# A change to a kernel

A Trainium2 kernel in Tile for eight cores. Each change is traced through the code before it is run; then its result is given, and at the end why.

## The inputs

From the reference program:

~~~python
kernel_name = 'mk_seq_postln_d1_jaxref_r4_942cfd'
~~~

The reference program's inputs, by name, type and shape, before any split over the cores:

~~~text
L0_attn_x: bfloat16 [4, 2048, 256]
L0_attn_sin: bfloat16 [1369, 16]
L0_attn_cos: bfloat16 [1369, 16]
L0_attn_w_qkv: bfloat16 [256, 768]
L0_attn_b_qkv: bfloat16 [768]
L0_attn_w_proj: bfloat16 [256, 256]
L0_attn_b_proj: bfloat16 [256]
L0_ffn_w_gate: bfloat16 [704, 256]
L0_ffn_w_up: bfloat16 [704, 256]
L0_ffn_w_down: bfloat16 [256, 704]
~~~

## The kernel

This version passes the check below.

~~~python
import concourse.bass as bass
import concourse.tile as tile
from concourse import mybir
from concourse.masks import make_identity
F32 = mybir.dt.float32
BF16 = mybir.dt.bfloat16
I32 = mybir.dt.int32
ALU = mybir.AluOpType
ACTF = mybir.ActivationFunctionType
AX = mybir.AxisListType
N_TOK, C, H, DH = 2048, 256, 16, 16
N_ROPE = 1369
PREFIX = N_TOK - N_ROPE
OWN = N_TOK // 2
INTER = 704
GROUP = [list(range(8))]
ALL = ("core_a", "core_b", "hbm")
def input_shard_spec():
    return {
        "L0_attn_x": (("core_a", "core_b"), None, None),
        "L0_ffn_w_gate": (ALL, None),
        "L0_ffn_w_up": (ALL, None),
        "L0_ffn_w_down": (ALL, None),
    }
def kernel(tc, ins, outs):
    nc = tc.nc
    x = ins["L0_attn_x"]
    cos, sin = ins["L0_attn_cos"], ins["L0_attn_sin"]
    w_qkv, b_qkv = ins["L0_attn_w_qkv"], ins["L0_attn_b_qkv"]
    w_proj, b_proj = ins["L0_attn_w_proj"], ins["L0_attn_b_proj"]
    w_gate, w_up, w_down = ins["L0_ffn_w_gate"], ins["L0_ffn_w_up"], ins["L0_ffn_w_down"]
    out = outs[0]
    V, S, G, T, SY = nc.vector, nc.scalar, nc.gpsimd, nc.tensor, nc.sync
    from contextlib import ExitStack
    with ExitStack() as es:
        pool = lambda **k: es.enter_context(tc.tile_pool(**k))
        cst = pool(name="cst", bufs=1)
        dram = pool(name="dram", bufs=1, space=bass.MemoryType.DRAM)
        wk = pool(name="wk", bufs=3)
        pP = pool(name="pP", bufs=15)
        psS = es.enter_context(tc.psum_pool(name="psS", bufs=3))
        psO = es.enter_context(tc.psum_pool(name="psO", bufs=1))
        psM = es.enter_context(tc.psum_pool(name="psM", bufs=1))
        pid = SY.partition_id()
        half = pid % 2
        vpid = V.partition_id()
        vhalf = vpid % 2
        es.enter_context(tc.manual_schedule())
        csn = cst.tile([128, 2, 16, DH], BF16, name="csn")
        p0, j0 = PREFIX // 16, PREFIX % 16
        for i in range(2):
            V.memset(csn[0 : p0 + 1, i], 1.0 - i)
        xn = cst.tile([128, 16, C], BF16, name="xn")
        xv = x[0, :, :].rearrange("(p j) c -> p j c", j=16)
        wqkv = cst.tile([128, 2, 3 * C], BF16, name="wqkv")
        wv_ = w_qkv[:, :].rearrange("(c p) n -> p c n", p=128)
        bqkv = cst.tile([1, 3 * C], BF16, name="bqkv")
        bv_bc = cst.tile([128, C], BF16, name="bv_bc")
        bp_bc = cst.tile([128, C], BF16, name="bp_bc")
        wp = cst.tile([128, 2, C], BF16, name="wp")
        wgu = cst.tile([88, 2, C], BF16, name="wgu")
        wd = cst.tile([32, INTER], BF16, name="wd")
        for i, src in ((0, cos), (1, sin)):
            S.dma_start(
                out=csn[p0 + 1 : 128, i],
                in_=src[16 - j0 : N_ROPE, :].rearrange("(p j) d -> p j d", j=16),
            )
        for i, src in ((0, cos), (1, sin)):
            S.dma_start(out=csn[p0 : p0 + 1, i, j0:16, :], in_=src[0 : 16 - j0, :].unsqueeze(0))
        S.dma_start(out=wqkv[:, :, 0 : 2 * C], in_=wv_[:, :, 0 : 2 * C])
        for q in range(4):
            hf = half if q < 2 else (1 - half)
            SY.dma_start(
                out=xn[:, q * 4 : q * 4 + 4, :],
                in_=xv[:, bass.ds(hf * 8 + (q % 2) * 4, 4), :],
            )
            if q == 0:
                SY.dma_start(out=bqkv[:], in_=b_qkv[:].unsqueeze(0))
        S.dma_start(out=wqkv[:, :, 2 * C : 3 * C], in_=wv_[:, :, 2 * C : 3 * C])
        SY.dma_start(out=bv_bc[:], in_=b_qkv[2 * C : 3 * C].partition_broadcast(128))
        SY.dma_start(out=bp_bc[:], in_=b_proj[:].partition_broadcast(128))
        SY.dma_start(out=wp[:], in_=w_proj[:, :].rearrange("(c p) n -> p c n", p=128))
        SY.dma_start(out=wgu[:, 0, :], in_=w_gate[:, :])
        SY.dma_start(out=wgu[:, 1, :], in_=w_up[:, :])
        SY.dma_start(out=wd[:], in_=w_down[:, :])
        ident = cst.tile([128, 128], BF16, name="ident")
        make_identity(nc, ident[:])
        identf = cst.tile([128, 128], F32, name="identf")
        one1 = cst.tile([1, 1], BF16, name="one1")
        G.memset(one1[:], 1.0)
        warm = cst.tile([1, 1], F32, name="warm")
        S.activation(warm[:], one1[:], ACTF.Exp)
        mhalf = cst.tile([128, 8], F32, name="mhalf")
        xT = [cst.tile([128, 2, 512], BF16, name=f"xT{i}") for i in range(4)]
        Tt = [cst.tile([128, 512], BF16, name=f"Tt{i}") for i in range(4)]
        KT = [[cst.tile([128, 512], BF16, name=f"KT{h}_{i}") for i in range(4)] for h in range(4)]
        QT = [[cst.tile([128, 512], BF16, name=f"QT{h}_{i}") for i in range(2)] for h in range(4)]
        vA = [cst.tile([128, 4, H, 32], BF16, name=f"vA{i}") for i in range(4)]
        tn = [cst.tile([128, 4, 4, 2, DH], BF16, name=f"tn{i}") for i in range(4)]
        bx = cst.tile([128, 8, C], F32, name="bx")
        bias_row = cst.tile([1, 2, H, 32], BF16, name="bias_row")
        wQK = [cst.tile([128, 2, H, 32], BF16, name=f"wqk{i}") for i in range(2)]
        bqk = cst.tile([128, 8], F32, name="bqk")
        def spread(eng, dst, src):
            eng.tensor_copy(dst[..., 0:16], src)
            eng.tensor_scalar(out=dst[..., 16:24], in0=src[..., 8:16], scalar1=-1.0, scalar2=0.0, op0=ALU.mult, op1=ALU.add)
            eng.tensor_copy(dst[..., 24:32], src[..., 0:8])
        for i in range(2):
            b_ = bqkv[:, i * C : (i + 1) * C].rearrange("p (h d) -> p h d", d=DH)
            d_ = bias_row[:, i]
            G.tensor_copy(d_[:, :, 0:16], b_)
            G.tensor_scalar(out=d_[:, :, 16:24], in0=b_[:, :, 8:16], scalar1=-1.0, scalar2=0.0, op0=ALU.mult, op1=ALU.add)
            G.tensor_copy(d_[:, :, 24:32], b_[:, :, 0:8])
        G.tensor_copy(identf[:], ident[:])
        G.memset(mhalf[:], -0.5)
        for k in range(4):
            G.memset(vA[k][:, :, :, 16:32], 0.0)
            G.memset(vA[k][:, :, :, 16:17], 1.0)
        def w_prep(i, hs):
            for c in range(2):
                src = wqkv[:, c, i * C : (i + 1) * C].rearrange("p (h d) -> p h d", d=DH)[:, hs]
                d_ = wQK[i][:, c, hs]
                V.tensor_copy(d_[:, :, 0:16], src)
                V.tensor_scalar(out=d_[:, :, 16:24], in0=src[:, :, 8:16], scalar1=-1.0, scalar2=None, op0=ALU.mult)
                V.tensor_copy(d_[:, :, 24:32], src[:, :, 0:8])
        dup = cst.tile([128, 4, 2, DH], BF16, name="dup")
        idv = ident[:].rearrange("p (g e d) -> p g e d", g=4, e=2)
        for e in range(2):
            V.tensor_tensor(out=dup[:, :, e, :], in0=idv[:, :, 0, :], in1=idv[:, :, 1, :], op=ALU.add)
        def psum(slot, shape, dt, name):
            if slot == "S":
                return psS.tile(shape, dt, name=name, tag="S")
            return psM.tile(shape, dt, name=name, tag="M")
        def tn_build(pc):
            hf = vhalf if pc < 2 else (1 - vhalf)
            for i in range(2):
                V.tensor_copy(
                    tn[pc][:, :, :, i, :],
                    csn[:, i, bass.ds(hf * 8 + (pc % 2) * 4, 4), :].unsqueeze(2).to_broadcast([128, 4, 4, DH]),
                )
        def do_T(pc, eng, slot="S"):
            ps = psum(slot, [128, 4, 128], BF16, "tps")
            for j in range(4):
                T.transpose(ps[:, j, :], tn[pc][:, j].rearrange("p g i d -> p (g i d)"), ident[:])
            f = S.copy if eng == "S" else V.tensor_copy
            f(Tt[pc][:], ps[:].rearrange("p j t -> p (j t)"))
        def do_xT(pc, eng, slot="S"):
            ps = psum(slot, [128, 2, 4, 128], BF16, "xps")
            for j in range(4):
                for c in range(2):
                    T.transpose(ps[:, c, j, :], xn[:, pc * 4 + j, c * 128 : c * 128 + 128], ident[:])
            f = S.copy if eng == "S" else V.tensor_copy
            f(xT[pc][:], ps[:].rearrange("p c j t -> p c (j t)"))
        def qk_mm(i, hg, pc, slot):
            ps = psum(slot, [128, 512], F32, "qkps")
            for c in range(2):
                T.matmul(
                    ps[:], lhsT=wQK[i][:, c, hg * 4 : hg * 4 + 4, :].rearrange("p h e -> p (h e)"),
                    rhs=xT[pc][:, c, :], start=(c == 0), stop=(c == 1),
                )
            return ps
        def do_K(hg, pc, slot="M"):
            k_evac(hg, pc, qk_mm(1, hg, pc, slot))
        def k_evac(hg, pc, ps):
            V.scalar_tensor_tensor(
                out=KT[hg][pc][:], in0=ps[:], scalar=bqk[:, 4 + hg : 5 + hg], in1=Tt[pc][:], op0=ALU.add, op1=ALU.mult
            )
        def gen_Q(hg, pc, slot="M", eng="V"):
            yield ("M", 0)
            ps = qk_mm(0, hg, pc, slot)
            yield ("E", us(512))
            qq = wk.tile([128, 512], BF16, name="qq", tag="qq")
            V.scalar_tensor_tensor(
                out=qq[:], in0=ps[:], scalar=bqk[:, hg : hg + 1], in1=Tt[pc][:], op0=ALU.add, op1=ALU.mult
            )
            yield ("M", 0)
            ps2 = psum(slot, [128, 512], F32, "qdps")
            T.matmul(ps2[:], lhsT=dup[:].rearrange("p g e d -> p (g e d)"), rhs=qq[:], start=True, stop=True)
            yield ("E", us(512))
            (S.copy if eng == "S" else V.tensor_copy)(QT[hg][pc][:], ps2[:])
        def do_TX(pc):
            ps0 = psM.tile([128, 512], BF16, name="tps", tag="M")
            ps1 = psO.tile([128, 1024], BF16, name="xps", tag="O")
            for j in range(4):
                T.transpose(ps0[:, j * 128 : j * 128 + 128], tn[pc][:, j].rearrange("p g i d -> p (g i d)"), ident[:])
            for j in range(4):
                for c in range(2):
                    o = (c * 4 + j) * 128
                    T.transpose(ps1[:, o : o + 128], xn[:, pc * 4 + j, c * 128 : c * 128 + 128], ident[:])
            V.tensor_copy(Tt[pc][:], ps0[:])
            V.tensor_copy(xT[pc][:], ps1[:].rearrange("p (c t) -> p c t", c=2))
        def do_V4(pc):
            ps = psS.tile([128, 4, C], F32, name="vps", tag="S")
            for j in range(4):
                for c in range(2):
                    T.matmul(
                        ps[:, j], lhsT=xT[pc][:, c, j * 128 : j * 128 + 128],
                        rhs=wqkv[:, c, 2 * C : 3 * C], start=(c == 0), stop=(c == 1),
                    )
            V.tensor_tensor(
                out=vA[pc][:, :, :, 0:16], in0=ps[:].rearrange("p j (h d) -> p j h d", d=DH),
                in1=bv_bc[:].rearrange("p (h d) -> p h d", d=DH).unsqueeze(1).to_broadcast([128, 4, H, DH]), op=ALU.add,
            )
        us = lambda n: (70 + n) / 960.0
        def gen_quant(src, dst, P, nb, tg, half_scale=False, over=False):
            n = nb * 16
            yield ("D", us(n) + 0.4)
            am = wk.tile([P, nb], F32, name="am" + tg, tag="am" + tg)
            sc = wk.tile([P, nb], F32, name="sc" + tg, tag="sc" + tg)
            rc = wk.tile([P, nb], F32, name="rc" + tg, tag="rc" + tg)
            v = src if over else wk.tile([P, nb, 16], F32, name="v" + tg, tag="v" + tg)[:]
            m = wk.tile([P, nb, 16], F32, name="m" + tg, tag="m" + tg)
            bc = lambda t: t[:].unsqueeze(2).to_broadcast([P, nb, 16])
            V.tensor_reduce(out=am[:], in_=src, axis=AX.X, op=ALU.max, apply_absolute_value=True)
            V.tensor_scalar(out=sc[:], in0=am[:], scalar1=(1.0 / 6.0) * (1 + 4e-7), scalar2=1e-12, op0=ALU.mult, op1=ALU.max)
            V.reciprocal(rc[:], sc[:])
            yield ("D", us(n))
            V.tensor_tensor(out=v, in0=src, in1=bc(rc), op=ALU.mult)
            yield ("D", us(n / 2))
            V.tensor_scalar(out=m[:].bitcast(I32), in0=v.bitcast(I32), scalar1=0x7F800000, scalar2=None, op0=ALU.bitwise_and)
            yield ("D", us(n / 2))
            V.tensor_scalar(out=m[:], in0=m[:], scalar1=1.0, scalar2=1.5 * 2.0**22, op0=ALU.max, op1=ALU.mult)
            yield ("D", us(n))
            V.tensor_tensor(out=v, in0=v, in1=m[:], op=ALU.add)
            yield ("D", us(n))
            V.tensor_tensor(out=v, in0=v, in1=m[:], op=ALU.subtract)
            yield ("D", us(n))
            V.scalar_tensor_tensor(out=dst, in0=v, scalar=0.5 if half_scale else 1.0, in1=bc(sc), op0=ALU.mult, op1=ALU.mult)
        blk = lambda ap: ap.rearrange("p (b e) -> p b e", e=16)
        mine = cst.tile([128, 544], BF16, name="mine")
        every = cst.tile([128, 8, 544], BF16, name="every")
        DB = [(0, 128), (128, 256), (256, 352), (352, 480), (480, 608), (608, 704)]
        def gen_weights():
            gq = cst.tile([88, 2, C], BF16, name="gq")
            dq = cst.tile([32, INTER], BF16, name="dq")
            for i in range(2):
                yield from gen_quant(blk(wgu[:, i, :]), blk(gq[:, i, :]), 88, 16, "x", half_scale=(i == 1))
            wdf = wk.tile([32, INTER], F32, name="h", tag="h")
            G.tensor_copy(wdf[:], wd[:])
            yield from gen_quant(blk(wdf[:]), blk(dq[:]), 32, 44, "h", over=True)
            yield ("M", 0)
            ps = psM.tile([128, 544], BF16, name="wps", tag="M")
            for i in range(2):
                for c in range(2):
                    T.transpose(ps[:, (i * 2 + c) * 88 : (i * 2 + c + 1) * 88], gq[:, i, c * 128 : c * 128 + 128], ident[0:88, 0:88])
            for c, (a, b) in enumerate(DB):
                T.transpose(ps[0 : b - a, 352 + c * 32 : 384 + c * 32], dq[:, a:b], ident[0:32, 0:32])
            yield ("E", 1.2)
            V.memset(mine[96:128, :], 0.0)
            V.tensor_copy(mine[:, 0:352], ps[:, 0:352])
            for c, (a, b) in enumerate(DB):
                V.tensor_copy(mine[0 : b - a, 352 + c * 32 : 384 + c * 32], ps[0 : b - a, 352 + c * 32 : 384 + c * 32])
            with tc.collective(replica_groups=GROUP, shared_outs=[every[:]], sems=1) as cc:
                (recv,) = cc.sems
                cc.remote_dma_broadcast_einops(every[:], mine[:], remote_sem=recv, repeat="R p f -> S p R f")
                cc.wait_inc(recv, 16, acquire=[every[:]])
        CH = [(0, 256), (256, 256), (512, 128), (640, 128), (768, 128), (896, 128)]
        order = [(0, 0), (1, 0), (0, 1), (0, 2), (0, 3), (1, 1), (1, 2), (1, 3)] + [(ci, hg) for ci in (2, 3, 4, 5) for hg in range(4)]
        steps = []
        for n, (ci, hg) in enumerate(order):
            q0, Q = CH[ci]
            KS = 512 // Q
            for ktg in range(16 // KS):
                for pr in range(2):
                    steps.append((ci, q0, Q, hg, ktg * KS, KS, pr))
        NP = len(steps) // 2
        rsum = cst.tile([128, OWN // 128, H], F32, name="rsum")
        sts, Ps, ops, onat = {}, {}, {}, {}
        def emit_S(i, defer=False):
            if i >= len(steps):
                return
            ci, q0, Q, hg, kt0, KS, pr = steps[i]
            for b in act + list(bg):
                if isinstance(b, Bg) and b.next and b.key in ((hg, "K"), (hg, "Q", q0 // 512)):
                    flush_m()
                    b.run()
            s = sts.get(i)
            if s is None:
                s = sts[i] = psS.tile([128, 2, 512], F32, name="sT", tag="S")
            qc = q0 % 512
            mms = []
            for k in range(KS):
                for gi in range(2):
                    r = 32 * (2 * pr + gi)
                    kt = kt0 + k
                    mms.append(lambda gi=gi, k=k, r=r, kt=kt: T.matmul(
                        s[:, gi, k * Q : (k + 1) * Q],
                        lhsT=KT[hg][kt // 4][r : r + 32, (kt % 4) * 128 : (kt % 4) * 128 + 128],
                        rhs=QT[hg][q0 // 512][r : r + 32, qc : qc + Q], start=True, stop=True,
                    ))
            if defer:
                return mms
            for f in mms:
                f()
        def busy(i, hg):
            if i >= len(steps):
                return
            s = sts[i] = psS.tile([128, 2, 512], F32, name="sT", tag="S")
            for a, n in DUM:
                T.matmul(s[:, a, 0:n], lhsT=KT[hg][0][:, 0:128], rhs=KT[hg][0][:, 0:n], start=True, stop=True)
        def emit_pair(i):
            a = emit_S(i, True) or []
            b = emit_S(i + 1, True) or []
            while a or b:
                for l in (a, b):
                    for f in l[:2]:
                        f()
                    del l[:2]
        def emit_E(i):
            p = pP.tile([128, 2, 512], BF16, name="pT", tag="P")
            S.activation(p[:], sts.pop(i)[:], ACTF.Exp, scale=0.25)
            Ps[i] = p
        def emit_PV(g):
            ci, q0, Q, hg, kt0, KS, _ = steps[2 * g]
            if kt0 == 0:
                if "oT" not in ops:
                    ops["oT"] = psO.tile([128, 2, 256], F32, name="oT", tag="O")
                ops[ci, hg] = ops["oT"][:, order.index((ci, hg)) % 2]
            o = ops[ci, hg]
            for k in range(KS):
                for pr in range(2):
                    p = Ps[2 * g + pr]
                    for gi in range(2):
                        h4 = 2 * pr + gi
                        kt = kt0 + k
                        T.matmul(
                            o[32 * h4 : 32 * h4 + 32, 0:Q], lhsT=vA[kt // 4][:, kt % 4, hg * 4 + h4, :],
                            rhs=p[:, gi, k * Q : (k + 1) * Q], start=(kt == 0), stop=(kt == 15),
                        )
            del Ps[2 * g], Ps[2 * g + 1]
            return kt0 + KS == 16
        def mtile(shape, dt, name):
            if tail_mode:
                return psS.tile(shape, dt, name=name, tag="S")
            return psM.tile(shape, dt, name=name, tag="M")
        def gen_finish_hg(ci, hg):
            q0, Q = CH[ci]
            nt = Q // 128
            o = ops.pop((ci, hg))
            if hg == 0:
                onat[ci] = wk.tile([128, nt, C], BF16, name="onat", tag="onat", bufs=4)
            yield ("D", us(Q))
            osb = wk.tile([128, Q], F32, name="osb", tag="osb")
            V.tensor_copy(osb[:], o[:, 0:Q])
            yield ("M", 0)
            ps = mtile([128, nt, 4, 32], F32, "onps")
            for t in range(nt):
                T.transpose(ps[:, t].rearrange("p g e -> p (g e)"), osb[:, t * 128 : t * 128 + 128], identf[:])
            yield ("E", 0.5)
            rc = rsum[:, q0 // 128 : q0 // 128 + nt, hg * 4 : hg * 4 + 4]
            V.reciprocal(rc, ps[:, :, :, 16])
            V.tensor_tensor(
                out=onat[ci][:, :, hg * 64 : hg * 64 + 64].rearrange("p t (g d) -> p t g d", d=DH),
                in0=ps[:, :, :, 0:16], in1=rc.unsqueeze(3).to_broadcast([128, nt, 4, DH]), op=ALU.mult,
            )
        tail_mode = []
        obs, left = {}, {}
        def gen_ln(src, dst, tg):
            yield ("D", us(256) + 0.3)
            st6 = wk.tile([128, 6], F32, name="st6" + tg, tag="st6" + tg)
            mv = wk.tile([128, 2], F32, name="mv" + tg, tag="mv" + tg)
            rs = wk.tile([128, 1], F32, name="rs" + tg, tag="rs" + tg)
            V.bn_stats(st6[:], src)
            V.bn_aggr(mv[:], st6[:])
            V.tensor_scalar(out=rs[:], in0=mv[:, 1:2], scalar1=1e-5, scalar2=None, op0=ALU.add)
            G.tensor_tensor(out=rs[:], in0=rs[:], in1=mhalf[:, 0:1], op=ALU.pow)
            yield ("L", 0.9)
            yield ("D", us(256))
            V.tensor_scalar(out=dst, in0=src, scalar1=mv[:, 0:1], scalar2=rs[:], op0=ALU.subtract, op1=ALU.mult)
        def send_out(ci):
            q0, Q = CH[ci]
            nt, j = Q // 128, q0 // 128
            every_o = wk.tile([128, 8, nt, C], BF16, name="every_o", tag="every_o", bufs=1)
            with tc.collective(replica_groups=GROUP, shared_outs=[every_o[:]], sems=1) as cc:
                (recv,) = cc.sems
                cc.remote_dma_broadcast_einops(
                    every_o[:].rearrange("p r t c -> p r (t c)"), obs[ci][:].rearrange("p t c -> p (t c)"),
                    remote_sem=recv, repeat="R p f -> S p R f",
                )
                cc.wait_inc(recv, 16, acquire=[every_o[:]])
            dst = out[:, :, :].rearrange("b (p h j) c -> p b h j c", h=2, p=128)
            last = ci == len(CH) - 1
            for r in range(8):
                e = S if last and r % 2 else SY
                e.dma_start(out=dst[:, r // 2, r % 2, j : j + nt, :], in_=every_o[:, r])
        def gen_ffn(ci, t, split=None):
            q0, Q = CH[ci]
            nt, j = Q // 128, q0 // 128 + t
            if t == 0:
                obs[ci] = wk.tile([128, nt, C], BF16, name="ob", tag="ob", bufs=3)
                left[ci] = nt
            yield ("M", 0)
            on = onat[ci]
            ps = mtile([128, 2, 128], BF16, "otps")
            for c in range(2):
                T.transpose(ps[:, c, :], on[:, t, c * 128 : c * 128 + 128], ident[:])
            yield ("E", us(128))
            oTb = wk.tile([128, 2, 128], BF16, name="oTb", tag="oTb")
            V.tensor_copy(oTb[:], ps[:])
            yield ("M", 0)
            yp = mtile([128, C], F32, "yp")
            for c in range(2):
                T.matmul(yp[:], lhsT=oTb[:, c, :], rhs=wp[:, c, :], start=(c == 0), stop=(c == 1))
            yield ("E", us(256))
            y = wk.tile([128, C], F32, name="y", tag="y")
            V.tensor_tensor(out=y[:], in0=yp[:], in1=bx[:, j, :], op=ALU.add)
            x1 = wk.tile([128, C], F32, name="x1", tag="x1")
            yield from gen_ln(y[:], x1[:], "a")
            xq = wk.tile([128, C], BF16, name="xq", tag="xq")
            yield from gen_quant(blk(x1[:]), blk(xq[:]), 128, 16, "x")
            yield ("M", 0)
            ps = mtile([128, 2, 128], BF16, "xqps")
            for c in range(2):
                T.transpose(ps[:, c, :], xq[:, c * 128 : c * 128 + 128], ident[:])
            yield ("E", us(128))
            xqT = wk.tile([128, 2, 128], BF16, name="xqT", tag="xqT")
            V.tensor_copy(xqT[:], ps[:])
            h = wk.tile([128, INTER], F32, name="h", tag="h")
            hq = wk.tile([128, INTER], BF16, name="hq", tag="hq")
            hqT = wk.tile([128, 6, 128], BF16, name="hqT", tag="hqT")
            if split is not None:
                y2 = psM.tile([128, C], F32, name="y2", tag="M")
                for s in range(2):
                    split(gen_half(s, xqT, h, hq, hqT, y2))
            for s in range(4 if split is None else 0):
                yield ("M", 0.6)
                gu = mtile([128, 2, 256], F32, "gu")
                for i in range(2):
                    for c in range(2):
                        o = (i * 2 + c) * 88
                        T.matmul(
                            gu[:, i, 0:176], lhsT=xqT[:, c, :], rhs=every[:, 2 * s : 2 * s + 2, o : o + 88],
                            start=(c == 0), stop=(c == 1),
                        )
                yield ("T", 0.2)
                th = wk.tile([128, 176], F32, name="thq", tag="thq", bufs=2)
                S.activation(th[:], gu[:, 0, 0:176], ACTF.Tanh, scale=0.5)
                yield ("E", 0.65)
                V.scalar_tensor_tensor(out=th[:], in0=th[:], scalar=1.0, in1=gu[:, 0, 0:176], op0=ALU.add, op1=ALU.mult)
                V.tensor_tensor(out=h[:, s * 176 : s * 176 + 176], in0=th[:], in1=gu[:, 1, 0:176], op=ALU.mult)
            yield ("W", 0)
            if split is None:
                yield from gen_down(h, hq, hqT)
                yield ("M", 0)
                y2 = mtile([128, C], F32, "y2")
                for c in range(6):
                    mm_down(y2, hqT, c)
                yield ("E", us(256))
            else:
                yield ("D", us(256))
            z = wk.tile([128, C], F32, name="z", tag="y")
            V.tensor_tensor(out=z[:], in0=y2[:], in1=x1[:], op=ALU.add)
            yield from gen_ln(z[:], obs[ci][:, t], "b")
            left[ci] -= 1
            if left[ci] == 0:
                send_out(ci)
        def mm_down(y2, hqT, c):
            a, b = DB[c]
            T.matmul(
                y2[:].rearrange("p (r n) -> p r n", r=8), lhsT=hqT[0 : b - a, c, :],
                rhs=every[0 : b - a, :, 352 + c * 32 : 384 + c * 32], start=(c == 0), stop=(c == 5),
            )
        def gen_half(s, xqT, h, hq, hqT, y2):
            n = 352
            yield ("G", 0.9)
            gu = psS.tile([128, 2, 512], F32, name="gu", tag="S")
            for i in range(2):
                for c in range(2):
                    o = (i * 2 + c) * 88
                    T.matmul(
                        gu[:, i, 0:n], lhsT=xqT[:, c, :], rhs=every[:, 4 * s : 4 * s + 4, o : o + 88],
                        start=(c == 0), stop=(c == 1),
                    )
            yield ("A", 0.35)
            th = wk.tile([128, n], F32, name="th", tag="th", bufs=2)
            S.activation(th[:], gu[:, 0, 0:n], ACTF.Tanh, scale=0.5)
            yield ("D", us(n))
            V.scalar_tensor_tensor(out=th[:], in0=th[:], scalar=1.0, in1=gu[:, 0, 0:n], op0=ALU.add, op1=ALU.mult)
            yield ("R", us(n))
            hv = h[:, s * n : s * n + n]
            V.tensor_tensor(out=hv, in0=th[:], in1=gu[:, 1, 0:n], op=ALU.mult)
            hb = blk(hv)
            am = wk.tile([128, 22], F32, name="amt", tag="amt", bufs=2)
            rc = wk.tile([128, 22], F32, name="rct", tag="rct", bufs=2)
            m = wk.tile([128, n], F32, name="mt", tag="mt", bufs=2)
            bc = lambda t_: t_[:].unsqueeze(2).to_broadcast([128, 22, 16])
            yield ("D", us(n))
            V.tensor_reduce(out=am[:], in_=hb, axis=AX.X, op=ALU.max, apply_absolute_value=True)
            yield ("D", 0.09)
            V.tensor_scalar(out=am[:], in0=am[:], scalar1=(1.0 / 6.0) * (1 + 4e-7), scalar2=1e-12, op0=ALU.mult, op1=ALU.max)
            yield ("D", 0.2)
            V.reciprocal(rc[:], am[:])
            yield ("D", us(n))
            V.tensor_tensor(out=hb, in0=hb, in1=bc(rc), op=ALU.mult)
            yield ("A", 0.35)
            S.activation(m[:], hv, ACTF.Abs, scale=2.0**22)
            yield ("D", us(n))
            V.scalar_tensor_tensor(out=hv, in0=m[:], scalar=1.5 * 2.0**22, in1=hv, op0=ALU.max, op1=ALU.add)
            yield ("D", us(n))
            V.scalar_tensor_tensor(out=hv, in0=m[:], scalar=1.5 * 2.0**22, in1=hv, op0=ALU.max, op1=ALU.subtract)
            yield ("D", us(n))
            V.scalar_tensor_tensor(
                out=blk(hq[:, s * n : s * n + n]), in0=hb, scalar=-1.0, in1=bc(am), op0=ALU.mult, op1=ALU.mult
            )
            yield ("M", 0.35)
            ps = mtile([128, 3, 128], BF16, "hqps")
            for c in range(3):
                a, b = DB[3 * s + c]
                T.transpose(ps[0 : b - a, c, :], hq[:, a:b], ident[:])
            yield ("E", us(256))
            V.tensor_copy(hqT[:, 3 * s : 3 * s + 2, :], ps[:, 0:2, :])
            S.copy(hqT[0:96, 3 * s + 2, :], ps[0:96, 2, :])
            yield ("P", 0.65)
            for c in range(3):
                mm_down(y2, hqT, 3 * s + c)
        def gen_down(h, hq, hqT):
            yield from gen_quant(blk(h[:]), blk(hq[:]), 128, 44, "h", over=True)
            yield ("M", 0)
            ps = mtile([128, 6, 128], BF16, "hqps")
            for c, (a, b) in enumerate(DB):
                T.transpose(ps[0 : b - a, c, :], hq[:, a:b], ident[:])
            yield ("E", us(384))
            for c in (0, 3):
                V.tensor_copy(hqT[:, c : c + 2, :], ps[:, c : c + 2, :])
                V.tensor_copy(hqT[0:96, c + 2, :], ps[0:96, c + 2, :])
        from collections import deque
        clk = {"act": 0.0, "dve": 0.0, "m": 0.0}
        bg = deque()
        pri, act = [], []
        class Bg:
            def __init__(self, make, key=None):
                self.key = key
                self.wait = 0
                self.ready = 0.0
                self.after = None
                self.gen = make(self)
                self.step()
            def step(self):
                self.next = next(self.gen, None)
            def run(self):
                while self.next:
                    self.step()
        def flush_m(extra=()):
            for b in list(pri) + list(act) + list(extra):
                while b.next and b.next[0] in "TE":
                    b.next = next(b.gen, None)
            clk["m"] = 0.0
        tn_build(0)
        def tx_half(e):
            ps0 = psM.tile([128, 256], BF16, name="tps", tag="M")
            ps = psS.tile([128, 512], BF16, name="xps", tag="S")
            for j in range(2):
                T.transpose(
                    ps0[:, j * 128 : j * 128 + 128], tn[0][:, 2 * e + j].rearrange("p g i d -> p (g i d)"), ident[:]
                )
            for j in range(2):
                for c in range(2):
                    o = (c * 2 + j) * 128
                    T.transpose(ps[:, o : o + 128], xn[:, 2 * e + j, c * 128 : c * 128 + 128], ident[:])
            S.copy(Tt[0][:, e * 256 : e * 256 + 256], ps0[:])
            V.tensor_copy(xT[0][:, :, e * 256 : e * 256 + 256], ps[:].rearrange("p (c t) -> p c t", c=2))
        def qk_half(i, e, ps):
            for c in range(2):
                T.matmul(
                    ps, lhsT=wQK[i][:, c, 0:4, :].rearrange("p h e -> p (h e)"),
                    rhs=xT[0][:, c, e * 256 : e * 256 + 256], start=(c == 0), stop=(c == 1),
                )
        def rope_half(i, e, ps):
            sl = slice(e * 256, e * 256 + 256)
            dst = KT[0][0][:, sl] if i else wk.tile([128, 512], BF16, name="qq", tag="qq")[:, 0:256]
            V.scalar_tensor_tensor(
                out=dst, in0=ps, scalar=bqk[:, 4 * i : 4 * i + 1], in1=Tt[0][:, sl], op0=ALU.add, op1=ALU.mult
            )
            return dst
        def dup_half(e, qq, f):
            ps = psM.tile([128, 256], F32, name="qdps", tag="M")
            T.matmul(ps[:], lhsT=dup[:].rearrange("p g e d -> p (g e d)"), rhs=qq, start=True, stop=True)
            f(QT[0][0][:, e * 256 : e * 256 + 256], ps[:])
        tx_half(0)
        w_prep(0, slice(0, 4))
        w_prep(1, slice(0, 4))
        bps = psO.tile([128, 8], F32, name="bps", tag="O")
        for i in range(2):
            for hg in range(4):
                T.matmul(
                    bps[:, i * 4 + hg : i * 4 + hg + 1],
                    lhsT=bias_row[:, i, hg * 4 : hg * 4 + 4, :].rearrange("p h e -> p (h e)"),
                    rhs=one1[:], start=True, stop=True,
                )
        V.tensor_copy(bqk[:], bps[:])
        ps = psS.tile([128, 2, 512], F32, name="qkh", tag="S")
        qk_half(0, 0, ps[:, 0, 0:256])
        qk_half(1, 0, ps[:, 1, 0:256])
        qq0 = rope_half(0, 0, ps[:, 0, 0:256])
        rope_half(1, 0, ps[:, 1, 0:256])
        tx_half(1)
        dup_half(0, qq0, S.copy)
        tn_build(1)
        emit_S(0)
        ps = psS.tile([128, 2, 512], F32, name="qkh", tag="S")
        qk_half(1, 1, ps[:, 0, 0:256])
        rope_half(1, 1, ps[:, 0, 0:256])
        emit_S(1)
        do_TX(1)
        emit_S(2)
        emit_S(3)
        do_K(0, 1, "M")
        tn_build(2)
        def more_weights():
            w_prep(0, slice(4, 16))
            w_prep(1, slice(4, 16))
        def second_q():
            ps = psM.tile([128, 256], F32, name="qkh2", tag="M")
            qk_half(0, 1, ps[:])
            dup_half(1, rope_half(0, 1, ps[:]), V.tensor_copy)
        early = {
            0: [(1.3, lambda: do_TX(2))],
            1: [(0.75, lambda: do_K(0, 2)), (1.0, lambda: tn_build(3))],
            2: [(1.3, lambda: do_TX(3))],
            3: [(0.75, lambda: do_K(0, 3))],
            5: [(1.2, lambda: do_V4(0))],
            4: [(1.3, lambda: (more_weights(), second_q()))],
            7: [(1.2, lambda: do_V4(1))],
            9: [(1.2, lambda: do_V4(2))],
            11: [(1.2, lambda: do_V4(3))],
        }
        def gen_K(hg):
            for pc in range(4):
                yield ("M", 0)
                ps = qk_mm(1, hg, pc, "M")
                yield ("E", us(512))
                k_evac(hg, pc, ps)
        def gen_misc():
            yield ("D", 0)
            for j in range(8):
                G.tensor_tensor(out=bx[:, j, :], in0=xn[:, j, :], in1=bp_bc[:], op=ALU.add)
        for hg in range(1, 4):
            bg.append(Bg(lambda b, hg=hg: gen_Q(hg, 0), (hg, "Q", 0)))
            bg.append(Bg(lambda b, hg=hg: gen_K(hg), (hg, "K")))
        bg.append(lambda b: gen_misc())
        bg.append(lambda b: gen_weights())
        for hg in range(4):
            bg.append(Bg(lambda b, hg=hg: gen_Q(hg, 1), (hg, "Q", 1)))
        def on_pv(g):
            ci, q0, Q, hg, _, _, _ = steps[2 * g]
            pri.append(Bg(lambda b: gen_finish_hg(ci, hg)))
            if hg == 3:
                for t in range(Q // 128):
                    bg.append((lambda b, t=t: gen_ffn(ci, t), pri[-1]))
        LAG = 6
        DUM = ((0, 512), (1, 128))
        pv_next = 0
        def spend(b, cost, at):
            clk["dve"] = max(clk["dve"], at) + cost
            b.ready = clk["dve"] + 0.13
        def pe_pieces(at, g, kinds, margin):
            g_used = 0
            for b in pri + act:
                while b.next and b.next[0] in kinds and b.ready + margin <= at:
                    if b.next[0] == "M":
                        if clk["m"] > at:
                            break
                        b.ready = at + 0.5
                        clk["m"] = 1e9
                    else:
                        if g_used or g + 2 >= NP:
                            break
                        g_used += 1
                    b.step()
            return g_used
        def background(g, now, end, lim):
            while len(act) < 3 and bg:
                e = bg[0]
                if isinstance(e, tuple):
                    if e[1].next:
                        break
                    e = e[0]
                bg.popleft()
                act.append(e if isinstance(e, Bg) else Bg(e))
            while True:
                at = max(clk["dve"], now)
                best = None
                for b in pri + act:
                    while b.next and (b.next[0] == "L" or b.next[0] == "W" and not b.wait):
                        b.ready += b.next[1]
                        b.step()
                    if b.next and b.next[0] in "DE" and (best is None or max(b.ready, at) < max(best.ready, at)):
                        best = b
                if best is None or at > lim or best.ready > at + 0.8:
                    break
                kind, cost = best.next
                spend(best, cost, max(at, best.ready))
                if kind == "E":
                    clk["m"] = best.ready
                best.step()
            pe_pieces(end, g, "MG", 0.2)
            pri[:] = [b for b in pri if b.next]
            act[:] = [b for b in act if b.next]
        def tanhs(at):
            for b in pri + act:
                if b.next and b.next[0] == "T" and b.ready <= at:
                    b.step()
                    clk["act"] += 0.2
                    b.ready = at + 0.5
        for g in range(NP):
            last = g == NP - 1
            now = clk["act"]
            emit_E(2 * g)
            tanhs(now + 0.9)
            emit_E(2 * g + 1)
            tanhs(now + 1.81)
            end = clk["act"] = clk["act"] + 1.81
            if g < 10:
                if g:
                    emit_S(2 * g + 3)
                if g >= 9:
                    pe_pieces(now + 0.9, g, "M", 0.4)
            else:
                busy(2 * g + 3, 0)
                pe_pieces(now + 1.0, g, "M", 0.2)
            lag = max(1, LAG - max(0, g - 13) // 2)
            if g < 10:
                emit_S(2 * g + 4)
            while pv_next <= g - lag:
                if emit_PV(pv_next):
                    on_pv(pv_next)
                pv_next += 1
            if g >= 10:
                pe_pieces(now + 1.4, g, "M", 0.2)
                emit_pair(2 * g + 3)
            for cost, fn in early.pop(g, []):
                flush_m()
                fn()
                clk["dve"] = max(clk["dve"], end) + cost
            if 9 <= g and not last:
                background(g, now, end, end - 0.2)
        while pv_next < NP:
            if emit_PV(pv_next):
                on_pv(pv_next)
            pv_next += 1
        def drain(pending):
            while any(b.next for b in pending):
                for b in pending:
                    if b.next:
                        if b.next[0] == "M":
                            flush_m(pending)
                        b.step()
        flag = cst.tile([128, 16], F32, name="flag")
        flags = cst.tile([128, 8, 16], F32, name="flags")
        fbit = cst.tile([1, 1], I32, name="fbit")
        ones = cst.tile([128, 128], F32, name="ones")
        def gen_flag():
            ok = wk.tile([128, OWN // 128 * H], F32, name="ok", tag="ok", bufs=1)
            ok2 = wk.tile([128, 1], F32, name="ok2", tag="ok2", bufs=1)
            r_ = rsum[:].rearrange("p t h -> p (t h)")
            yield ("D", 0.5)
            G.memset(ones[:], 1.0)
            V.tensor_scalar(out=ok[:], in0=r_, scalar1=1e-20, scalar2=None, op0=ALU.is_ge)
            V.scalar_tensor_tensor(out=ok[:], in0=r_, scalar=1e20, in1=ok[:], op0=ALU.is_le, op1=ALU.mult)
            V.tensor_reduce(out=ok2[:], in_=ok[:], axis=AX.X, op=ALU.min)
            V.tensor_scalar(out=ok2[:], in0=ok2[:], scalar1=-1.0, scalar2=1.0, op0=ALU.mult, op1=ALU.add)
            yield ("M", 0)
            ps = mtile([128, 1], F32, "fps")
            T.matmul(ps[:], lhsT=ones[:], rhs=ok2[:], start=True, stop=True)
            yield ("E", 0.2)
            V.tensor_copy(flag[:], ps[:].to_broadcast([128, 16]))
            with tc.collective(replica_groups=GROUP, shared_outs=[flags[:]], sems=1) as cc:
                (recv,) = cc.sems
                cc.remote_dma_broadcast_einops(flags[:], flag[:], remote_sem=recv, repeat="R p f -> S p R f")
                cc.wait_inc(recv, 16, acquire=[flags[:]])
            yield ("D", 0.2)
            fm = wk.tile([1, 1], F32, name="fm", tag="fm", bufs=1)
            V.tensor_reduce(out=fm[:], in_=flags[0:1].rearrange("p r f -> p (r f)"), axis=AX.X, op=ALU.max)
            V.tensor_scalar(out=fbit[:], in0=fm[:], scalar1=1.0, scalar2=0.0, op0=ALU.min, op1=ALU.max)
        def last_pieces(gens):
            tail_mode.append(True)
            eng = {"D": 0.0, "P": 0.0, "A": 0.0}
            on = {"D": "D", "E": "D", "R": "D", "M": "P", "G": "P", "P": "P", "A": "A", "T": "A", "W": "D", "L": "D"}
            held = set()
            for b in gens:
                b.ready = 0.0
            while any(b.next for b in gens):
                best = None
                for i, b in enumerate(gens):
                    if not b.next:
                        continue
                    kind, cost = b.next
                    if kind == "L":
                        b.ready += cost
                        b.step()
                        break
                    if kind == "W":
                        if b.wait:
                            continue
                        b.step()
                        break
                    if kind in "MG" and len(held) >= 3:
                        continue
                    if kind == "P" and b.after is not None and b.after.next:
                        continue
                    start = max(b.ready, eng[on[kind]])
                    if best is None or start < best[0] - 1e-9:
                        best = (start, b, kind, cost)
                else:
                    start, b, kind, cost = best
                    if kind in "MG":
                        held.add(b)
                        cost = cost or 0.4
                    elif kind in "ER":
                        held.discard(b)
                    eng[on[kind]] = start + cost
                    b.ready = start + cost + (0.13 if on[kind] == "D" else 0.25)
                    b.step()
            tail_mode.clear()
        tail = []
        def split_for(b):
            def split(g):
                def counted():
                    yield from g
                    b.wait -= 1
                b.wait += 1
                k = Bg(lambda _: counted())
                k.ready = b.ready
                k.after = tail[-1] if b.wait == 2 else None
                tail.append(k)
            return split
        def start(e):
            return Bg(e[0] if isinstance(e, tuple) else e)
        flush_m()
        rest_ = act + [start(e) for e in list(bg)[:-1]]
        for b in pri:
            b.run()
        lt = Bg(lambda b: gen_ffn(len(CH) - 1, 0, split_for(b)))
        tail += [lt] + rest_ + [Bg(lambda b: gen_flag())]
        last_pieces(tail)
        redo = nc.values_load(fbit[0:1, 0:1], min_val=0, max_val=1)
        with tc.If(redo > 0):
            def scores(t, hd):
                hg, r = hd // 4, 32 * (hd % 4)
                halves = []
                for k2 in range(2):
                    s = psS.tile([128, 2, 512], F32, name="sN", tag="S")
                    for k in range(2):
                        T.matmul(
                            s[:, k], lhsT=QT[hg][t // 4][r : r + 32, (t % 4) * 128 : (t % 4) * 128 + 128],
                            rhs=KT[hg][2 * k2 + k][r : r + 32, :], start=True, stop=True,
                        )
                    halves.append(s)
                return halves
            for t in range(OWN // 128):
                for hd in range(H):
                    ss = scores(t, hd)
                    mx = wk.tile([128, 2], F32, name="mx", tag="mxs", bufs=1)
                    nm = wk.tile([128, 1], F32, name="nm", tag="nms", bufs=1)
                    for k2 in range(2):
                        V.tensor_reduce(
                            out=mx[:, k2 : k2 + 1], in_=ss[k2][:].rearrange("p a b -> p (a b)"), axis=AX.X, op=ALU.max
                        )
                    V.tensor_reduce(out=nm[:], in_=mx[:], axis=AX.X, op=ALU.max)
                    V.tensor_scalar(out=nm[:], in0=nm[:], scalar1=-0.25, scalar2=None, op0=ALU.mult)
                    o = ops["oT"][:, 0, 0:32]
                    for k2 in range(2):
                        p = pP.tile([128, 8, 128], BF16, name="pN", tag="P")
                        S.activation(p[:].rearrange("p a b -> p (a b)"), ss[k2][:].rearrange("p a b -> p (a b)"), ACTF.Exp, bias=nm[:], scale=0.25)
                        ps = psM.tile([128, 8, 128], BF16, name="ptps", tag="M")
                        for k in range(8):
                            T.transpose(ps[:, k], p[:, k], ident[:])
                        pt = pP.tile([128, 8, 128], BF16, name="pTs", tag="P")
                        V.tensor_copy(pt[:], ps[:])
                        for k in range(8):
                            kt = 8 * k2 + k
                            T.matmul(
                                o, lhsT=pt[:, k], rhs=vA[kt // 4][:, kt % 4, hd, :], start=(kt == 0), stop=(kt == 15)
                            )
                    V.reciprocal(nm[:], o[:, 16:17])
                    V.tensor_scalar(
                        out=xT[t // 4][:].rearrange("p c f -> p (c f)").rearrange("p (t c) -> p t c", c=C)[:, t % 4, hd * DH : hd * DH + DH],
                        in0=o[:, 0:16], scalar1=nm[:], scalar2=None, op0=ALU.mult,
                    )
            for ci, (q0, Q) in enumerate(CH):
                for t in range(Q // 128):
                    onat[ci] = xT[q0 // 512][:].rearrange("p c f -> p (c f)").rearrange("p (t c) -> p t c", c=C)[:, q0 % 512 // 128 :, :]
                    drain([Bg(lambda b: gen_ffn(ci, t))])
~~~

## The check

Each version is built for the chip and then run in the instruction-level simulator with its race detector on. The run must end, and the outputs must be finite and agree with the reference within bounds. A version can fail by a data race, a semaphore race, a deadlock, NaN or inf, wrong values, a read of memory that it has not written, or a refusal by the build. The simulator fills memory that was never written with NaN and refuses most reads of bytes that still belong to an earlier tile. Tile gives a tile its slot at its first write; tiles of one tag take their slots in the order in which the code first writes them, while other ready work may be reordered; a deadlock over slots is found when the kernel is built.

## Change 1, to the kernel above

~~~diff
--- before.py
+++ after.py
@@ -423,7 +423,7 @@
                 for s in range(2):
                     split(gen_half(s, xqT, h, hq, hqT, y2))
             for s in range(4 if split is None else 0):
-                yield ("M", 0.6)
+                yield ("M", 0.35)
                 gu = mtile([128, 2, 256], F32, "gu")
                 for i in range(2):
                     for c in range(2):
@@ -648,26 +648,18 @@
                 for t in range(Q // 128):
                     bg.append((lambda b, t=t: gen_ffn(ci, t), pri[-1]))
         LAG = 6
+        A_AT, B_AT, C_AT, EPRI = 1.4, 1.75, 0.6, 0.3
         DUM = ((0, 512), (1, 128))
         pv_next = 0
         def spend(b, cost, at):
             clk["dve"] = max(clk["dve"], at) + cost
             b.ready = clk["dve"] + 0.13
-        def pe_pieces(at, g, kinds, margin):
-            g_used = 0
+        def pe_pieces(at):
             for b in pri + act:
-                while b.next and b.next[0] in kinds and b.ready + margin <= at:
-                    if b.next[0] == "M":
-                        if clk["m"] > at:
-                            break
-                        b.ready = at + 0.5
-                        clk["m"] = 1e9
-                    else:
-                        if g_used or g + 2 >= NP:
-                            break
-                        g_used += 1
+                while b.next and b.next[0] == "M" and max(b.ready, clk["m"]) <= at:
+                    b.ready = at + (b.next[1] or 0.15) + 0.25
+                    clk["m"] = 1e9
                     b.step()
-            return g_used
         def background(g, now, end, lim):
             while len(act) < 3 and bg:
                 e = bg[0]
@@ -684,8 +676,10 @@
                     while b.next and (b.next[0] == "L" or b.next[0] == "W" and not b.wait):
                         b.ready += b.next[1]
                         b.step()
-                    if b.next and b.next[0] in "DE" and (best is None or max(b.ready, at) < max(best.ready, at)):
-                        best = b
+                    if b.next and b.next[0] in "DE":
+                        key = max(b.ready, at) - (EPRI if b.next[0] == "E" else 0)
+                        if best is None or key < bkey:
+                            best, bkey = b, key
                 if best is None or at > lim or best.ready > at + 0.8:
                     break
                 kind, cost = best.next
@@ -693,15 +687,15 @@
                 if kind == "E":
                     clk["m"] = best.ready
                 best.step()
-            pe_pieces(end, g, "MG", 0.2)
+            pe_pieces(end + C_AT)
             pri[:] = [b for b in pri if b.next]
             act[:] = [b for b in act if b.next]
         def tanhs(at):
             for b in pri + act:
-                if b.next and b.next[0] == "T" and b.ready <= at:
+                if b.next and b.next[0] == "T" and b.ready <= at + 0.15:
                     b.step()
                     clk["act"] += 0.2
-                    b.ready = at + 0.5
+                    b.ready = max(b.ready, at) + 0.4
         for g in range(NP):
             last = g == NP - 1
             now = clk["act"]
@@ -714,10 +708,10 @@
                 if g:
                     emit_S(2 * g + 3)
                 if g >= 9:
-                    pe_pieces(now + 0.9, g, "M", 0.4)
+                    pe_pieces(now + 0.9)
             else:
                 busy(2 * g + 3, 0)
-                pe_pieces(now + 1.0, g, "M", 0.2)
+                pe_pieces(now + A_AT)
             lag = max(1, LAG - max(0, g - 13) // 2)
             if g < 10:
                 emit_S(2 * g + 4)
@@ -726,7 +720,7 @@
                     on_pv(pv_next)
                 pv_next += 1
             if g >= 10:
-                pe_pieces(now + 1.4, g, "M", 0.2)
+                pe_pieces(now + B_AT)
                 emit_pair(2 * g + 3)
             for cost, fn in early.pop(g, []):
                 flush_m()
@@ -827,9 +821,16 @@
         def start(e):
             return Bg(e[0] if isinstance(e, tuple) else e)
         flush_m()
-        rest_ = act + [start(e) for e in list(bg)[:-1]]
+        rest_ = list(act)
+        while len(bg) > 1:
+            e = bg.popleft()
+            drain(rest_[:-1])
+            rest_ = rest_[-1:] + [start(e)]
         for b in pri:
             b.run()
+        n_ = max(0, len(rest_) - 1)
+        drain(rest_[:n_])
+        del rest_[:n_]
         lt = Bg(lambda b: gen_ffn(len(CH) - 1, 0, split_for(b)))
         tail += [lt] + rest_ + [Bg(lambda b: gen_flag())]
         last_pieces(tail)
~~~

### Trace

1. The diff, hunk by hunk.
 - The gate/up piece yields `("M", 0.35)` instead of 0.6, so only the clock estimate moves.
 - `A_AT, B_AT, C_AT, EPRI` are new Python floats. `pe_pieces(at)` loses `g`, `kinds` and `margin`, and the "G" branch. It decides when pieces on `psM` tag "M" (one buffer) are written.
 - `background` picks by `key`, with "E" pieces favoured by 0.3. Its last call becomes `pe_pieces(end + C_AT)`.
 - `tanhs` has a looser test and another `b.ready`; it touches `wk` tag "thq" (bufs=2).
 - Three calls in the main loop take the new signature.
 - The tail drains waiting FFN pieces one by one before `last_pieces`. It touches `psM`, the `wk` tags, `obs`, `onat` and `every_o`.

2. Names and signatures. `C_AT` and `EPRI` are assigned before the `g` loop calls `background`. All four calls pass one argument. `bkey` is read only when `best` is not None, because `best is None or key < bkey` stops first. No name is read before it is set.

3. Does dropping "G" strand a piece? `yield ("G", 0.9)` stands only in `gen_half`, which `split` creates, and only `lt` passes `split`. `lt` is made after the loop and `last_pieces` handles "G" itself. No "G" piece exists while `pe_pieces` runs.

4. Can two `psM` tiles be open at once, so that the second first write waits for a copy written later? An M step needs `max(b.ready, clk["m"]) <= at` and then sets `clk["m"] = 1e9`, before `b.step()`. The `while` then stops for this piece and every other. The value falls in two places: `if kind == "E": clk["m"] = best.ready`, followed by `best.step()` which emits the evacuation, and `flush_m`, which steps every piece in "TE" first.
 A middle trip: gate/up M writes `gu`, the next yield is T, `tanhs` writes `th`, and E reads `th` and `gu`. Only then may another M pass. `emit_S` calls `flush_m()` before `b.run()`, and `run` opens and empties its own tiles in turn. One tile at a time holds under the new margins.

5. Does the earlier issue read something not yet written? `at` may now be `end + 0.6`, ahead of the estimated clock. The generator's order fixes emission: the copy into `xqT` or `osb` comes before the yield that precedes its reader. The clock chooses positions only, and Tile adds the waits from the accesses. The early piece may stall TensorE, which costs time.

6. Tag "thq", bufs=2: T now passes at `at + 0.15`. A piece reaches T only after its M, and E follows before any other M, so one `th` lives at a time.

7. The new priority: can an accumulator half be overwritten before `osb` copies it? `ops["oT"]` has two halves, chosen by `order.index % 2`. The narrow chunks take 4 values of `g` each, so a half is written again 4 values after its group ends. `gen_finish_hg` enters `pri` with `ready` 0.0, so its D key equals `at`, the least any D can have, and `pri` wins ties by being scanned first. Only an E can precede it, and step 4 allows one open E. After that E no other follows until another M is issued, so the copy is chosen in the next `background` call or, if the vector clock is ahead, in a following one. Four calls of 1.81 us each give ample room.

8. Could FFN gate/up run before the `every` collective is written? `gen_weights` is queued before the four second-half Q pieces and all FFN pieces. The first FFN piece needs `(0, 3)`, order index 4, which ends at `g` = 39. Weights enter when the Q and K pieces ahead are gone; those are forced by `emit_S` for hg 1 to 3 at the latest by about `g` = 31. The weight work is some 26 short pieces with nothing but the Q pieces competing, and an FFN piece must itself go through two M pieces, a layer norm and a quantisation before it reads `every`. This rests on the estimated clock, but the margin is wide.

9. Buffers of `wk`, bufs=3: `act` still has at most three members (`len(act) < 3`), and each FFN holds one live `x1`, one `h`, and `y` or `z` in turn. Three users fit three slots. `onat` has 4 and `ob` 3; a fifth live `onat` would need `ci` = 0's or 1's reader still open when `(5, 0)` is written near `g` = 112.

10. The tail. Total `NP`: 8 groups of 8 plus 16 of 4 = 128. `lag` reaches 1 at `g` = 23, so PV 127 is emitted after the loop and appends the `ci` = 5 FFN as the last `bg` entry. `len(bg) > 1` leaves exactly that one, as the former `[:-1]` did.
 First trip with three acts: pop, drain two, keep one, start one. Later trips drain one and start one. The last drains to one member. With `act` empty, `rest_[:-1]` is empty on the first trip, and `n_` is 0 if at most one entry is popped. Live FFN pieces never exceed three, and before `last_pieces` one stands beside `lt`.

11. Does a drained FFN read `onat` before its finish? `pri` runs only after the while loop now. Drained entries are `ci` ≤ 4; the `ci` = 4 finish joins `pri` at `g` = 112 and has fifteen background calls to complete. What stays in `pri` belongs to `ci` = 5, whose reader `lt` is made after `b.run()`.

12. `psM` inside `drain`: `flush_m(pending)` precedes each M step, covering `pri`, `act` and the started piece. The undrained member was flushed or stands before its first M. After the drains no "M" tile is open, so `pri` runs cleanly and `y2` in `psM` follows.

13. `every_o` (bufs=1) and the collectives: `send_out` calls are emitted whole, one after another, in the same program on all eight cores. Each has its own `recv` and `wait_inc(recv, 16, acquire=...)`. The DMA page of the Trainium skill makes the full 16 the sign of landed data; the waits are untouched. `drain` calls them closer together, which changes no pairing.

14. Weighing: no operand, shape or bank changes; the edits move emission order under the same gate. The riskiest new access is the drained FFN's read of `onat` ahead of `pri`'s run, closed by `len(bg) > 1` with `pri` scanned first over the last sixteen trips. The residue is clock-dependent order in steps 7 and 8. The forecast is a pass.

Verdict before the run: it passes the check (chance of passing: 88 in 100).

### Result

The version passed the check.

## Why change 1 passed

A near version deadlocked:

~~~text
concourse.bass_interp.DeadlockException: Deadlock detected!
Tile x1_5367 (needed by I-5454, InstTensorScalarPtr from kernel.py::369) is waiting for a slot of tag 'x1' (without tag= or offset=, a tile's tag is its name) of pool 'wk' (bufs=3); all of that tag's slots are held by x1_4685, x1_4955, x1_5332.
Tile gu_5485 (needed by I-5486, InstMatmult from kernel.py::470) is waiting for a slot of tag 'S' of pool 'psS' (bufs=3); all of that tag's slots are held by fps_5361, gu_5447, otps_5333.
If the tiles on a line above must be live at the same time, raise bufs= for their tag or give some of them another tag.
[cut]
~~~

From that version to this one:

~~~diff
--- before.py
+++ after.py
@@ -822,7 +822,14 @@
             return Bg(e[0] if isinstance(e, tuple) else e)
         flush_m()
-        rest_ = act + [start(e) for e in list(bg)[:-1]]
+        rest_ = list(act)
+        while len(bg) > 1:
+            e = bg.popleft()
+            drain(rest_[:-1])
+            rest_ = rest_[-1:] + [start(e)]
         for b in pri:
             b.run()
+        n_ = max(0, len(rest_) - 1)
+        drain(rest_[:n_])
+        del rest_[:n_]
         lt = Bg(lambda b: gen_ffn(len(CH) - 1, 0, split_for(b)))
         tail += [lt] + rest_ + [Bg(lambda b: gen_flag())]
~~~

The rule comes from the code and the message: `x1` has three slots (`wk`, `bufs=3`), and each FFN generator holds one from its first layer norm until `z` is formed from `y2` and `x1`.

While the loop runs, `len(act) < 3` bounds the users. The tail is where this could break. The near version's `rest_ = act + [start(e) for e in list(bg)[:-1]]` hands every open and queued FFN to `last_pieces` beside `lt`; that function limits PSUM holders with `held` but never counts `x1`. Its message shows the result: a fourth tile, `x1_5367`, waits while `x1_4685`, `x1_4955` and `x1_5332` hold all slots, and `gu_5485` waits for `psS`, held by `fps_5361`, `gu_5447` and `otps_5333`. Likely the vector instruction I-5454 stands ahead of the work that would free those PSUM slots, which older FFNs need to reach `z`; the message does not name that chain.

Here `drain(rest_[:-1])` finishes older generators before `start(e)` adds one, and `del rest_[:n_]` leaves at most one beside `lt`. Two FFNs then need two `x1` slots.

The earlier passing kernel had the same `rest_` line. Likely its pacing left few FFNs open at the tail; no printed count shows it.

On a chip. No chip run of this version is shown, and a pass in the simulator leaves that open.

The trace in hindsight. Steps 9 and 10 decided it: one `x1` per FFN, at most three live, and one beside `lt` at the end. Step 14 instead ranked the `onat` read as riskiest.

Step 7, "4 values after" and "Four calls", is one short: a half that closes with pair 67 is written again by pair 72, and five `background` calls, `g` = 68 to 72, lie between. The conclusion stands.

Step 8, "some 26 short pieces", is false: three `gen_quant` runs of 7 plus M and E make 23. Its "nothing but the Q pieces competing" is false: `gen_finish_hg` pieces in `pri` compete too. Its "are gone" is too strong: `act` holds three, so the weights enter while up to two of the seven entries ahead are still open. Its "two M pieces" is short: `otps`, `yp` and `xqps` make three before `every` is read.

Step 9, "a fifth live `onat`" tied to `(5, 0)` "near `g` = 112", is false: `(4, 0)` opens the fifth, after its last pair, `g` = 99; `(5, 0)` opens the sixth, after `g` = 115.

Step 13 takes the 16 from the rule for one DMA; for `recv` in these broadcasts it is 2 from each of the eight senders.

Step 14, "no operand, shape or bank changes", is false: a drained FFN's `mtile` finds `tail_mode` empty and takes `psM`, where `last_pieces` gave it `psS`. Its "last sixteen trips" is loose: `background`, which alone picks the D pieces, runs fifteen times, `g` = 112 to 126; in the last trip only `tanhs` and `pe_pieces` scan `pri`.

The pass settles the clock-order doubts of steps 7 and 8 for this schedule.

To carry over. When a change to pacing or draining alters how many generators are open together in a manually scheduled tail, count the tiles each holds across its yields against `bufs` of every tag, SBUF tags such as `x1` included, not only the PSUM tags that the scheduler tracks.
